# A change to a kernel

A Trainium2 kernel in raw Bass. Each change is traced through the code before it is run; then its result is given, and at the end why.

## The inputs

From the reference program:

~~~python
kernel_name = 'mk_gnn_ffn_d4_gnn_r16_9f5d5f'
~~~

The reference program's inputs, by name, type and shape:

~~~text
x: float32 [625, 768]
src: int32 [10000]
dst: int32 [10000]
edge_type_3: int32 [10000]
node_type_3: int32 [625]
L0_gnn_t: float32 []
L0_gnn_W1: float32 [768, 1536]
L0_gnn_b1: float32 [1536]
L0_gnn_bn_gamma: float32 [1536]
L0_gnn_bn_beta: float32 [1536]
L0_gnn_bn_mean: float32 [1536]
L0_gnn_bn_var: float32 [1536]
L0_gnn_W2: float32 [1536, 768]
L0_gnn_b2: float32 [768]
L0_ffn_gate_w: float32 [8, 768]
L0_ffn_w1: float32 [8, 768, 192]
L0_ffn_b1: float32 [8, 192]
L0_ffn_w2: float32 [8, 192, 768]
L0_ffn_b2: float32 [8, 768]
L1_gnn_W1: float32 [768, 768]
L1_gnn_b1: float32 [768]
L1_gnn_W2: float32 [768, 768]
L1_gnn_b2: float32 [768]
L1_ffn_router_w: float32 [8, 768]
L1_ffn_w1: float32 [8, 128, 768]
L1_ffn_w2: float32 [8, 768, 128]
L2_gnn_W1: float32 [1024, 768]
L2_gnn_att_src1: float32 [8, 128]
L2_gnn_att_dst1: float32 [8, 128]
L2_gnn_b1: float32 [1024]
L2_gnn_W2: float32 [768, 1024]
L2_gnn_att_src2: float32 [1, 768]
L2_gnn_att_dst2: float32 [1, 768]
L2_gnn_b2: float32 [768]
L2_ffn_slot_params: float32 [768, 8, 4]
L2_ffn_scale: float32 []
L2_ffn_W_down: float32 [8, 768, 96]
L2_ffn_b_down: float32 [8, 96]
L2_ffn_W_up: float32 [8, 96, 768]
L2_ffn_b_up: float32 [8, 768]
L3_gnn_node_emb: float32 [3, 128]
L3_gnn_w_rel1: float32 [3, 896, 896]
L3_gnn_w_root1: float32 [896, 896]
L3_gnn_b1: float32 [896]
L3_gnn_w_rel2: float32 [3, 896, 768]
L3_gnn_w_root2: float32 [896, 768]
L3_gnn_b2: float32 [768]
L3_gnn_w_rel3: float32 [3, 768, 768]
L3_gnn_w_root3: float32 [768, 768]
L3_gnn_b3: float32 [768]
L3_ffn_gate_w: float32 [8, 768]
L3_ffn_w1: float32 [8, 768, 192]
L3_ffn_b1: float32 [8, 192]
L3_ffn_w2: float32 [8, 192, 768]
L3_ffn_b2: float32 [8, 768]
~~~

## The kernel

This version passes the check below. Parts that the changes do not touch are left out, as marked.

~~~python
import numpy as np
import concourse.bass as bass
import concourse.mybir as mybir
from concourse.alu_op_type import AluOpType as ALU
from contextlib import ExitStack
f32, f32r = mybir.dt.float32, mybir.dt.float32r
bf16, i16, i32, u32 = mybir.dt.bfloat16, mybir.dt.int16, mybir.dt.int32, mybir.dt.uint32
ACT = mybir.ActivationFunctionType
AX = mybir.AxisListType
P = 128
NODES, D = 625, 768
NT, TN = 5, 125
NP = NODES + 1
CH = [(0, 314), (314, 312)]
KD = D // P
EDGES = 10000
ET = EDGES // TN
HALF = NP // 2
FRACTION = 2.0 ** -12
SPAN = 16
SPANS = ET // SPAN
assert SPAN * SPANS == ET and SPAN * TN < 2048
ROUNDER = 1.5 * 2.0 ** 23
TYPE_DIM = 128
D1 = D + TYPE_DIM
K1 = D1 // P
RELS = 3
EXPERTS = 8
HEADS, HEAD_DIM = 8, 128
SLOTS = 32
# ... lines 31 to 37 stand in the diff
UP_UNITS = dict(g0=12, f0=12, f1=8, f3=12)
# ... lines 39 to 53 left out
FIRST_UNIT, at = {}, 0
for kind, key in SEQ_A + SEQ_B + SEQ_C:
# ... lines 56 to 60 left out
COLS, at = {}, 0
# ... lines 62 to 67 left out
def plan_groups():
    groups = []
    where = {}
    def add(label, idx, sem, value):
        where[label, idx] = len(groups)
        groups.append((sem, value))
    def several(label, n, sem, first=0, per=1):
# ... lines 75 to 95 left out
    def rows(c):
        for i in range(2):
            add("g2p_asT", 2 * c + i, "g2p_asT_read", 2 * c + i + 1)
        for i in range(4):
# ... lines 100 to 115 stand in the diff
    several("g0_xT", 2 * NT, "g0_xT_copied")
# ... lines 117 to 139 left out
    attention_groups("g2p", HEADS)
# ... lines 141 to 157 left out
    for key, k in (("g3a", K1), ("g3b", K1), ("g3c", KD)):
# ... lines 159 to 168 left out
def families():
    table = {}
    def family(kind, totals):
        base = 0
        for layer, total in totals:
            table[layer + "_" + kind] = (kind, base)
            base += total
    def each(layers, total):
        return [(s, total) for s in layers.split()]
# ... lines 178 to 181 left out
        for layer in "f0_x f1_x g2_x f2_x g3a_h g3b_h g3c_h f3_x".split():
# ... lines 183 to 186 left out
    family("T_pad", each("g0_x f0_x f1_x g2_x f2_x g3a_h g3b_h g3c_h f3_x", 2))
    for layer in "g0_x f0_x f1_x g2_x f2_x g3a_h g3b_h g3c_h f3_x".split():
# ... lines 189 to 195 stand in the diff
    family("bias_full", [("g0", 16), ("f0", 64), ("g1", 16), ("g1b", 16), ("g2", 16), ("f2", 16), ("g3a", 16),
                         ("g3b", 16), ("g3c", 16), ("f3", 64)])
# ... lines 198 to 201 left out
    for kind in ("rounded", "whole", "counted"):
        family(kind, each("A R0 R1", SPANS * NT))
    family("whole_added", each("A R0 R1", (SPANS - 1) * NT))
# ... lines 205 to 211 stand in the diff
        family(kind, [("g2p", n * HEADS), ("g2q", n)])
    family("asT_read", [("g2p", 8), ("g2q", 2)])
# ... lines 214 to 217 left out
def network(nc, x_in, edges_in, wa, wb, wc, cols_in, bias_in, rows_in, att_in, scalars_in, w_down_in,
            w_up_in, emb_in, types_in, out):
    ctx = ExitStack()
    with ctx:
        sems = {}
        def S(event):
            name = FAMILY.get(event, (event, 0))[0]
            if name not in sems:
                sems[name] = ctx.enter_context(nc.semaphore(name))
            return sems[name]
        def E(event, count):
            return S(event), count + FAMILY.get(event, (event, 0))[1]
# ... lines 230 to 241 left out
        def at_(name, shape, dt, off):
            return nc.alloc_sbuf_tensor_at(name, shape, dt, offset=off)
# ... lines 244 to 246 left out
        XT = region(2 * up32(K1 * NP * 4) + 64)
        HT = region(2 * 12 * NP * 4)
        NM = region(2 * NT * D1 * 4)
        xt_lo_off = XT + up32(K1 * NP * 4)
# ... lines 251 to 253 left out
        nm_hi = at_("nm_hi", [TN, NT, D1], f32r, NM)
        nm_lo = at_("nm_lo", [TN, NT, D1], f32r, NM + NT * D1 * 4)
        xn = at_("xn", [TN, NT, D], f32, HT)
        e_hi = at_("e_hi", [TN, NT, D], f32r, HT + 15360)
        e_lo = at_("e_lo", [TN, NT, D], f32r, HT + 30720)
        acc = at_("acc", [TN, NT, D1], f32, HT)
        rel = at_("rel", [TN, RELS, NT, NP], f32r, HT + 17920)
# ... lines 261 to 267 left out
        HD = HEAD_DIM + 2
        h1 = at_("h1", [TN, NT, HEADS, HD], f32, NM)
# ... lines 270 to 273 left out
        prob = [at_(f"prob{i}", [TN, NT, NP], f32, XT + i * up32(NT * NP * 4)) for i in range(2)]
        uB = [at_(f"uB{i}", [TN, 2, NP], f32, XT + 2 * up32(NT * NP * 4) + i * up32(2 * NP * 4)) for i in range(2)]
# ... lines 276 to 278 left out
        sp_hi = at_("sp_hi", [P, KD, SLOTS], f32r, XT + up32(KD * NP * 4))
        sp_lo = at_("sp_lo", [P, KD, SLOTS], f32r, xt_lo_off + up32(KD * NP * 4))
        adj = new("adj", [TN, NT, NP], f32r)
# ... lines 282 to 311 left out
        sp_tmp = at_("sp_tmp", [P, KD, SLOTS], f32, tmp_off)
        used_small = [0]
        def sm(n):
            a = used_small[0]
            used_small[0] += n
            assert used_small[0] <= SMALL
            return small[:, a:a + n]
        stats, moments, rstd = sm(NT * 12), sm(NT * 2), sm(NT)
        t_col, slot_scale, tiny, rounder, unrounder = (sm(1) for _ in range(5))
        dinv, rel_inv = sm(NT), sm(RELS * NT)
        peak, peak_all = sm(8), sm(2)
        bn_s, bn_b = sm(12), sm(12)
        iota8, rel_index = sm(8), sm(1)
        logit8, prob8, hot8, top8, idx8f = (sm(NT * 8) for _ in range(5))
# ... lines 326 to 332 stand in the diff
        asT = at_("asT", [2, NP], f32, gat_small)
        uT = at_("uT", [HEADS, NP], f32, gat_small + up32(NP * 4))
        vT = at_("vT", [HEADS, NP], f32, gat_small + 2 * up32(NP * 4))
        assert gat_small + 3 * up32(NP * 4) <= NM + 2 * NT * D1 * 4
        head_sel = at_("head_sel", [HEADS, HEADS, P], f32, ht_lo_off + 8 * NP * 4)
        uv = at_("uv", [TN, 2, NT, 8], f32, ht_lo_off + 8 * NP * 4 + 4096)
        asB = at_("asB", [TN, 2, NP], f32, tmp_off)
        mean = at_("mean", [TN, 2, NT, HEAD_DIM], f32, tmp_off)
# ... lines 341 to 347 left out
        def f2_new(name, shape):
            off = f2s[0]
            f2s[0] += up32(int(np.prod(shape[1:])) * 4)
            assert f2s[0] <= NM + 2 * NT * D1 * 4
            return at_(name, shape, f32, off)
# ... lines 353 to 355 left out
        logitsT, combineT = f2_new("logitsT", [SLOTS, NP]), f2_new("combineT", [SLOTS, NP])
        tildeT = f2_new("tildeT", [P, KD, SLOTS])
# ... lines 358 to 370 stand in the diff
        whole_parts = {"A": at_("whole_parts_A", [TN, NT, HALF], f32, HT + 52224),
                       "R": at_("whole_parts_R", [TN, NT, HALF], f32, xt_lo_off)}
# ... lines 373 to 377 left out
        def bank(label, i):
            return banks[WHERE[label, i] % 8]
        def col(name, i=None):
            a, b = COLS[name]
            return cols[:, a:b] if i is None else cols[:, a + i:a + i + 1]
        def await_group(engine, label, i):
            engine.wait_ge(*E("group_closed", WHERE[label, i] + 1))
        def f(ap):
            return ap.bitcast(f32)
# ... lines 387 to 501 left out
        def _(act):
            done = [0]
            def link(ins):
                done[0] += 1
                ins.then_inc(S("act_step"), 1)
                act.wait_ge(*E("act_step", done[0]))
# ... lines 508 to 514 left out
            def root_of_variance(s):
                act.wait_ge(*E(s + "_var", 1))
                act.activation(rstd[0:TN], rstd[0:TN], ACT.Sqrt).then_inc(S(s + "_std"), 1)
            def xT_high(label, k):
                for i in range(2 * NT):
                    n, (a, b) = i // 2, ((0, 4), (4, k))[i % 2]
                    await_group(act, label, i)
# ... lines 522 to 530 stand in the diff
                    ft, (c0, cn) = i // 2, CH[i % 2]
# ... lines 532 to 573 left out
            def expert_layer(s, tiles, func, biased):
                root_of_variance(s)
                xT_high(s + "_xT", KD)
                for c, (c0, cn) in enumerate(CH):
                    await_group(act, s + "_routerT", c)
                    act.activation(router_T[:, c0:c0 + cn], bank(s + "_routerT", c)[0:EXPERTS, 0:cn], ACT.Copy
                                   ).then_inc(S(s + "_routerT_read"), 1)
                act.wait_ge(*E(s + "_shifted", 1))
                act.activation(prob8[0:TN], prob8[0:TN], ACT.Exp).then_inc(S(s + "_exp"), 1)
                hidden(s, tiles, func, (lambda m: dict(bias=col(s + "_b1", m))) if biased else (lambda m: {}),
                       s + "_weighted")
# ... lines 585 to 617 left out
            for i in range(2 * NT):
                n, (a, b) = i // 2, ((0, 4), (4, KD))[i % 2]
                await_group(act, "g0_xT", i)
                act.activation(xT_full[:, a:b, n * TN:(n + 1) * TN],
                               bank("g0_xT", i)[:, 0:(b - a) * TN].rearrange("p (k n) -> p k n", n=TN),
                               ACT.Copy).then_inc(S("g0_xT_copied"), 1)
# ... lines 624 to 637 left out
            act.activation(dinv[0:TN], dinv[0:TN], ACT.Sqrt).then_inc(S("g1_dinv"), 1)
# ... lines 639 to 642 left out
            expert_layer("f0", 12, ACT.Gelu, True)
# ... lines 644 to 650 stand in the diff
            for i in range(2 * NT):
# ... lines 652 to 671 left out
            def attention(layer, heads):
                act.wait_ge(*E(layer + "_max_done", NT * heads))
                def head_out(h):
                    for i, (a, b) in enumerate(((0, 4), (4, NT))):
# ... lines 676 to 678 left out
                        act.activation(head_T[:, a * TN:b * TN], bank("g2p_outT", 2 * h + i)[:, 0:(b - a) * TN],
# ... lines 680 to 702 stand in the diff
            act.wait_ge(*E("g2p_scores", 8 * 2 * NT))
            act.dma_start(att[:, :, 0:D], att_in[2:4, 0:D].unsqueeze(0).to_broadcast([TN, 2, D])
                          ).then_inc(S("g2q_att_full"), 16)
            for i in range(2 * NT):
                n, c = i % NT, i // NT
                await_group(act, "g2b", i)
                act.activation(h2[:, n, c * 384:(c + 1) * 384], bank("g2b", i)[0:TN, 0:384], ACT.Copy
# ... lines 710 to 719 stand in the diff
            xT_high("f2_xT", KD)
# ... lines 721 to 731 left out
            fill_bias("g3a_bias_full", 4, D1)
# ... lines 733 to 746 stand in the diff
                    act.wait_ge(*E("g3a_acc", 2 * NT))
# ... lines 748 to 755 left out
        def _(dve):
            done = [0]
            def link(ins):
                done[0] += 1
                ins.then_inc(S("dve_step"), 1)
                dve.wait_ge(*E("dve_step", done[0]))
# ... lines 762 to 768 stand in the diff
                            last = node_stats(n, c)
                    link(last)
                for n in range(NT):
                    last = dve.bn_aggr(moments[0:TN, 2 * n:2 * n + 2], stats[0:TN, 12 * n:12 * n + 12])
                link(last)
                TS(rstd[0:TN], moments[0:TN].rearrange("p (n k) -> p n k", k=2)[:, :, 1], LN_EPS, None, ALU.add
# ... lines 775 to 780 stand in the diff
            def add_bias(s, n_cols=D):
# ... lines 782 to 788 left out
            def xT_low_half(label, k):
                clear_pad(label + "_pad")
                for i in range(2 * NT):
# ... lines 792 to 794 left out
                    TT(xT_lo[:, a:b, at], bank(label, i)[:, 0:(b - a) * TN].rearrange("p (k n) -> p k n", n=TN),
                       f(xT_hi[:, a:b, at]), ALU.subtract).then_inc(S(label + "_low"), 1)
            def nodes_low(width, src, high, low):
                for n in range(NT):
# ... lines 799 to 805 stand in the diff
                TT(dst_place[:], dst_place[:], edge[:, 1], ALU.add).then_inc(S("dst_split"), 1)
                TS(dst_adds[:], dst_adds[:], FRACTION - 1.0, 1.0, ALU.mult, ALU.add).then_inc(S("dst_split"), 1)
                dve.wait_ge(*E("dst_split", 3 * (sweeps[0][0] != "A") + 3))
                def hot(label, source, t, k):
                    TS(src_hot[:, k], iota[:, 0:NODES], source[:, bass.ds(t, 1)], None, ALU.is_equal
                       ).then_inc(S(label + "_hot"), 1)
                    TS(dst_hot[:, k], iota[:, 0:HALF + 1], dst_place[:, bass.ds(t, 1)], dst_adds[:, bass.ds(t, 1)],
                       ALU.is_equal, ALU.mult).then_inc(S(label + "_hot"), 1)
                def settle(label, target, span):
                    for s in range(NT):
                        i = span * NT + s
                        dve.wait_ge(*E(label + "_rounded", i + 1))
                        if span and (i >= NT + 4 or label == "R1"):
                            dve.wait_ge(*E(label + "_fraction_added", max(0, min(i - NT - 3, (SPANS - 2) * NT))))
                            if i - 4 >= (SPANS - 1) * NT:
                                dve.wait_ge(*E(label + "_fraction_summed", i - 3 - (SPANS - 1) * NT))
                        dst = fraction_parts[:, i % 4] if span else target[:, s, HALF:NP]
                        STT(dst, rounded[:, i % 2], -ROUNDER, bank(label, i)[0:TN, 0:HALF],
                            ALU.add, ALU.subtract).then_inc(S(label + "_counted"), 1)
# ... lines 825 to 829 left out
                for n, (label, source, target, span) in enumerate(spans):
                    first, used = span * SPAN, span * (SPAN - 1)
                    for t in range(OSLOTS):
                        if n:
                            before, last = spans[n - 1][0], spans[n - 1][3]
                            if t < OSLOTS - 1:
                                dve.wait_ge(*E(before + "_hot_used", last * (SPAN - 1) + SPAN - OSLOTS + t + 1))
                            else:
                                await_group(dve, before, last * NT + NT - 1)
                        hot(label, source, first + t, t)
# ... lines 840 to 845 stand in the diff
                            hot(label, source, q * OSLOTS + (first + k), k)
# ... lines 847 to 854 left out
            def add_to_nodes(s, label, factor=None, between=None):
                for i in range(2 * NT):
# ... lines 857 to 861 left out
                    else:
                        STT(x[:, n, at], bank(label, i)[0:TN, 0:384], factor[0:TN, n:n + 1], x[:, n, at],
                            ALU.mult, ALU.add).then_inc(S(s + "_x"), 1)
# ... lines 865 to 952 left out
            def expert_layer(s, tiles, measured=True):
                layer_norm(s, lambda n: xn[:, n], measured)
                dve.memset(cpad[:], 0.0).then_inc(S(s + "_cpad_clear"), 1)
                dve.memset(f(cT_hi[:, NODES:NP]), 0.0).then_inc(S(s + "_cT_pad"), 1)
                dve.memset(f(cT_lo[:, NODES:NP]), 0.0).then_inc(S(s + "_cT_pad"), 1)
                xT_low_half(s + "_xT", KD)
                route(s)
                hidden_low(s, tiles, True)
                add_to_nodes(s, s + "_down")
# ... lines 962 to 1007 left out
            for j in range(2 * KD + 1):
                if j < 2 * KD:
                    (c0, cn), ft = CH[j % 2], j // 2
                    at, T, R = slice(c0, c0 + cn), tmp[:, j % 2, 0:cn], tmp[:, 2 + j % 2, 0:cn]
                    dve.wait_ge(*E("g0_den_read", j + 1))
                    link(dve.reciprocal(R, R))
                    TT(T, bank("g0_num", j)[:, 0:cn], R, ALU.mult).then_inc(S("g0_num_read"), 1)
# ... lines 1015 to 1026 left out
            dve.reciprocal(dinv[0:TN], dinv[0:TN]).then_inc(S("g1_deg_ready"), 1)
            for s in range(NT):
                at = slice(s * TN, (s + 1) * TN)
                TT(adj[:, s, at], f(adj[:, s, at]), ident[0:TN, 0:TN], ALU.add).then_inc(S("self_loops"), 1)
            dve.wait_ge(*E("g0_residual", 2 * NT))
            dve.memset(bias8[:], 0.0).then_inc(S("f0_rows_clear"), 1)
# ... lines 1033 to 1043 stand in the diff
            messages_low("g1a", "g1a_agg", KD)
            dve.wait_ge(*E("g1b_bias_full", 16))
            for i in range(2 * NT + 1):
                if i < 2 * NT:
# ... lines 1048 to 1050 left out
                    STT(xn[:, n, at], bank("g1a", i)[0:TN, 0:384], dinv[0:TN, n:n + 1], bias[:, at],
                        ALU.mult, ALU.add).then_inc(S("g1a_read"), 1)
# ... lines 1053 to 1055 left out
                if i >= 1:
# ... lines 1057 to 1059 left out
                    TT(nm_lo[:, n, at], xn[:, n, at], f(nm_hi[:, n, at]), ALU.subtract).then_inc(S("g1b_nodes_low"), 1)
            messages_low("g1b", "g1b_agg", KD)
            await_group(dve, "g1b_agg", 2 * KD - 1)
            for s in range(NT):
                at = slice(s * TN, (s + 1) * TN)
                TT(adj[:, s, at], f(adj[:, s, at]), ident[0:TN, 0:TN], ALU.subtract).then_inc(S("no_self_loops"), 1)
# ... lines 1066 to 1075 left out
            dve.tensor_copy(head_sel[:], ident[0:8, 0:8].unsqueeze(2).to_broadcast([8, 8, P])).then_inc(S("head_sel"), 1)
# ... lines 1077 to 1118 left out
            def attention(layer, heads):
                dve.memset(uT[:, NODES:NP], 0.0).then_inc(S(layer + "_pads"), 1)
                dve.memset(vT[:, NODES:NP], 0.0).then_inc(S(layer + "_pads"), 1)
                TS(a_src5[0:TN], a_src[0:TN], 0.2, None, ALU.mult)
                dve.wait_ge(*E(layer + "_max_done", NT * heads))
# ... lines 1124 to 1130 left out
                for i in range(4):
                    dst, (a, b) = (uT, vT)[i // 2], ((0, 4), (4, NT))[i % 2]
                    await_group(dve, layer + "_uvT", i)
# ... lines 1134 to 1172 stand in the diff
            link(dve.memset(a_dst[0:TN], 0.0))
# ... lines 1174 to 1190 left out
            dve.wait_ge(*E("g2q_scores", 2))
# ... lines 1192 to 1197 stand in the diff
                    if i % 2 == 0:
                        link(TS(sum8[0:TN, n:n + 1], bank("g2q_agg", i)[0:TN, 384:385], 1e-16, None, ALU.add))
# ... lines 1200 to 1225 stand in the diff
                    dve.wait_ge(*E("f2_squared", n))
                dve.tensor_tensor_reduce(f2_junk[:], xn[:, n], xn[:, n], 1.0, 0.0, ALU.mult, ALU.add,
# ... lines 1228 to 1231 left out
            for n in range(NT):
                TS(xn[:, n], xn[:, n], sum8[0:TN, n:n + 1], None, ALU.mult).then_inc(S("f2_unit"), 1)
            for i in range(2 * NT):
# ... lines 1235 to 1237 left out
                TT(xT_lo[:, a:b, at], bank("f2_xT", i)[:, 0:(b - a) * TN].rearrange("p (k n) -> p k n", n=TN),
                   f(xT_hi[:, a:b, at]), ALU.subtract).then_inc(S("f2_xT_low"), 1)
# ... lines 1240 to 1283 left out
            TS(type_hot[:], node_type_i[:], rel_index[0:RELS], None, ALU.is_equal).then_inc(S("type_hot"), 1)
            for n in range(NT):
                await_group(dve, "g3_emb", n)
                dve.tensor_copy(acc[:, n, D:D1], bank("g3_emb", n)[0:TN, 0:TYPE_DIM]).then_inc(S("g3_emb_low"), 1)
# ... lines 1288 to 1292 left out
            for r in range(RELS - 1):
                last = TT(rel_source[:, r], rel_source[:, r], src_plus[:], ALU.mult)
            link(last)
# ... lines 1296 to 1313 stand in the diff
                    at = slice(n * TN, (n + 1) * TN)
# ... lines 1315 to 1320 stand in the diff
                    at = slice(c * width, (c + 1) * width)
                    await_group(dve, key + "_root", i)
                    TT(acc[:, n, at], bank(key + "_root", i)[0:TN, 0:width], bias[:, at], ALU.add
                       ).then_inc(S(key + "_acc"), 1)
                for r in range(RELS):
# ... lines 1326 to 1333 left out
                    dve.wait_ge(*E(key + "_acc", 2 * NT * (r + 1)))
                    for i in range(2 * NT):
                        n, c = i % NT, i // NT
                        at = slice(c * width, (c + 1) * width)
                        await_group(dve, f"{key}_rel{r}", i)
# ... lines 1339 to 1357 stand in the diff
                g = WHERE[label, i]
                if g >= 8:
                    pe.wait_ge(*E(*GROUPS[g - 8]))
                return banks[g % 8]
            closed = [0]
            def close(ins, label, i):
                assert WHERE[label, i] == closed[0], (label, i)
                closed[0] += 1
                ins.then_inc(S("group_closed"), 1)
            def three(dst, l_hi, l_lo, r_hi, r_lo, start, stop):
# ... lines 1368 to 1378 stand in the diff
                                            ident[0:TN, 0:TN])
                    close(last, label, i)
# ... lines 1381 to 1461 left out
            def expert_layer(s, tiles, gate):
# ... lines 1463 to 1580 left out
            pe.wait_ge(*E("head_sel", 1))
# ... lines 1582 to 1589 left out
            def attention(layer, heads, product):
                pe.wait_ge(*E(layer + "_uv", 2))
                for i in range(4):
# ... lines 1593 to 1595 left out
                        last = pe.transpose(dst[0:8, (n - a) * TN:(n - a + 1) * TN], uv[:, i // 2, n], ident[0:TN, 0:TN])
# ... lines 1597 to 1624 stand in the diff
                    close(last, "g2p_outT", 2 * h + i)
# ... lines 1626 to 1642 left out
            pe.wait_ge(*E("slots_split", 1))
# ... lines 1644 to 1703 left out
            for n in range(NT):
                dst = open_bank("g3_emb", n)
                close(pe.matmul(dst[0:TN, 0:TYPE_DIM], type_hot[:, n * TN:(n + 1) * TN], emb[:], start=True, stop=True),
                      "g3_emb", n)
# ... lines 1708 to 1714 stand in the diff
                pe.wait_ge(*E(key + "_nodes_low", NT))
                for r in range(RELS):
                    if key == "g3a":
                        if r == 0:
                            pe.wait_ge(*E("last_relation", NT))
# ... lines 1720 to 1748 left out
    for key, n in feeds.items():
# ... lines 1750 to 1791 left out
~~~

## The check

Each version is built for the chip and then run in the instruction-level simulator with its race detector on. The run must end, and the outputs must be finite and agree with the reference within bounds. A version can fail by a data race, a semaphore race, a deadlock, NaN or inf, wrong values, a read of memory that it has not written, or a refusal by the build. The simulator fills memory that was never written with NaN and refuses most reads of bytes that still belong to an earlier tile.

## Change 1, to the kernel above

~~~diff
--- before.py
+++ after.py
@@ -31,7 +31,7 @@
 SLOT_H = 96
 UNIT, UNIT_WIDE = 768, 896
 RING = 3
-SMALL = 592
+SMALL = 608
 EXPERT_LAG = 5
 LN_EPS = 1e-5
 FAR = -2.0 ** 100
@@ -100,16 +100,19 @@
             add("g2p_asB", 4 * c + i, "g2p_asB_read", 4 * c + i + 1)
     def attention_groups(layer, heads):
         several(layer + "_uvT", 4, layer + "_uvT_read")
+        def broadcast(h):
+            for i in range(4):
+                add(layer + "_uvB", 4 * h + i, layer + "_uvB_read", 4 * h + i + 1)
+        broadcast(0)
         for h in range(heads + 2):
-            if h < heads:
-                for i in range(4):
-                    add(layer + "_uvB", 4 * h + i, layer + "_uvB_read", 4 * h + i + 1)
+            if layer == "g2p" and 1 <= h <= heads:
+                for i in range(2):
+                    add("g2p_agg", 2 * (h - 1) + i, "g2p_mean", 2 * (h - 1) + i + 1)
+            if h + 1 < heads:
+                broadcast(h + 1)
             if layer == "g2p" and h >= 2:
                 for i in range(2):
                     add("g2p_outT", 2 * (h - 2) + i, "g2p_relu", 2 * (h - 2) + i + 1)
-            if layer == "g2p" and 1 <= h <= heads:
-                for n in range(NT):
-                    add("g2p_agg", NT * (h - 1) + n, "g2p_mean", NT * (h - 1) + n + 1)
     add("g0_maxT", 0, "g0_max_read", 1)
     add("g0_maxB", 0, "g0_maxB_read", 1)
     sweep("A")
@@ -189,7 +192,7 @@
         table[layer + "T_pad"] = table.pop(layer + "_T_pad")
     family("activated", [("g0", 24), ("f0", 24), ("f1", 16), ("f3", 24)])
     family("weighted", [("f0", 24), ("f1", 16), ("f3", 24)])
-    family("x", each("g0 f0 g1 f1 g2 f2", 2 * NT) + [("g3", NT), ("f3", 2 * NT)])
+    family("x", each("g0 f0 g1 f1 g2 f2 g3 f3", 2 * NT))
     for kind, n in (("routed", 1), ("routerT_read", 2), ("shifted", 1), ("exp", 1), ("probs", 1), ("combine", 1), ("cT_pad", 2), ("cT_high", NT),
                     ("combineT", NT), ("cpad_clear", 1)):
         family(kind, each("f0 f1 f3", n))
@@ -205,7 +208,7 @@
     family("fraction_added", each("A R0 R1", (SPANS - 2) * NT))
     family("fraction_summed", each("A R0 R1", NT))
     family("counts_ready", each("A R0 R1", NT))
-    family("nodes", each("g3b g3c", NT))
+    family("nodes", each("g3b g3c", 2 * NT))
     family("acc", each("g3a g3b g3c", 2 * NT * FEEDS))
     for kind, n in (("asB_read", 2), ("max_done", NT), ("uvB_read", 4), ("shift", NT), ("leaky", NT), ("powers", 1),
                     ("prob", 1)):
@@ -326,7 +329,7 @@
         sum8, run8 = sm(NT), sm(8)
         sel8 = sm(SLOTS)
         a_src, a_dst, a_src5, a_max = (sm(NT * 8) for _ in range(4))
-        no_edge = sm(NT)
+        no_edge, slot_sum = sm(NT), sm(KD * 4)
         a_part = sm(NT * 4)
         idx8 = new("idx8", [P, NT * 8], u32)
         emb = at_("emb", [RELS, TYPE_DIM], f32, tmp_off + 3200)
@@ -358,13 +361,13 @@
         slot_hidden = f2_new("slot_hidden", [SLOT_H, EXPERTS, 4])
         hidden_diag = f2_new("hidden_diag", [SLOT_H, EXPERTS * 36])
         slot_out = f2_new("slot_out", [SLOTS, D])
-        slot_sum, col_peak, col_sum = f2_new("slot_sum", [P, KD * 4]), f2_new("col_peak", [TN, NT]), f2_new("col_sum", [TN, NT])
+        col_peak, col_sum = f2_new("col_peak", [TN, NT]), f2_new("col_sum", [TN, NT])
         row_peak, row_sum = f2_new("row_peak", [SLOTS, 1]), f2_new("row_sum", [SLOTS, 1])
         f2_junk = f2_new("f2_junk", [TN, D])
         node_type_i = at_("node_type_i", [RELS, NODES], i32, tmp_off)
-        types = at_("types", [TN, ET], f32, NM)
-        src_plus = at_("src_plus", [TN, ET], f32, NM + 320)
-        rel_source = at_("rel_source", [TN, RELS - 1, ET], f32, NM + 640)
+        types = at_("types", [TN, ET], f32, xt_lo_off + 6400)
+        src_plus = at_("src_plus", [TN, ET], f32, xt_lo_off + 6400 + 320)
+        rel_source = at_("rel_source", [TN, RELS - 1, ET], f32, xt_lo_off + 6400 + 640)
         rounded = at_("rounded", [TN, 2, HALF], f32, tmp_off)
         fraction_parts = at_("fraction_parts", [TN, 4, HALF], f32, tmp_off + up32(2 * HALF * 4))
         assert up32(2 * HALF * 4) + 4 * HALF * 4 <= TSLOTS * CH[0][1] * 4
@@ -522,9 +525,9 @@
                     act.activation(xT_hi[:, a:b, n * TN:(n + 1) * TN],
                                    bank(label, i)[:, 0:(b - a) * TN].rearrange("p (k n) -> p k n", n=TN),
                                    ACT.Copy).then_inc(S(label + "_high"), 1)
-            def nodes_high(full, width, src, high):
+            def nodes_high(full, width, src, high, before=0):
                 for n in range(NT):
-                    act.wait_ge(*E(full, n + 1))
+                    act.wait_ge(*E(full, before + n + 1))
                     act.activation(nm_hi[:, n, 0:width], src[:, n, 0:width], ACT.Copy).then_inc(S(high), 1)
             def messages_high(key, label, k, first=0):
                 for i in range(2 * k):
@@ -644,7 +647,7 @@
             act.wait_ge(*E("f0_x", 2 * NT))
             fill_bias("g1_bias_full", 2, D)
             root_of_variance("g1")
-            nodes_high("g1_scaled_nodes", D, xn, "g1_nodes_high")
+            nodes_high("g1_xn", D, xn, "g1_nodes_high")
             act.wait_ge(*E("g1_bias_used", 1))
             fill_bias("g1b_bias_full", 1, D)
             messages_high("g1a", "g1a_agg", KD)
@@ -680,23 +683,26 @@
                                        ACT.Relu, bias=col("g2_b1", h)).then_inc(S("g2p_relu"), 1)
                     act.wait_ge(*E("g2p_relu", 2 * h + 2))
                     act.activation(hT_hi[:, h, 0:NODES], head_T[:], ACT.Copy).then_inc(S("g2p_high"), 1)
+                def logit_parts(h):
+                    for i in range(4):
+                        c0, cn = CH[i % 2]
+                        await_group(act, layer + "_uvB", 4 * h + i)
+                        act.activation(uB[h % 2][:, i // 2, c0:c0 + cn], bank(layer + "_uvB", 4 * h + i)[0:TN, 0:cn],
+                                       ACT.Copy).then_inc(S(layer + "_uvB_read"), 1)
+                logit_parts(0)
                 for h in range(heads + 2):
-                    if h < heads:
-                        for i in range(4):
-                            c0, cn = CH[i % 2]
-                            await_group(act, layer + "_uvB", 4 * h + i)
-                            act.activation(uB[h % 2][:, i // 2, c0:c0 + cn], bank(layer + "_uvB", 4 * h + i)[0:TN, 0:cn],
-                                           ACT.Copy).then_inc(S(layer + "_uvB_read"), 1)
                     if 1 <= h <= heads:
                         act.wait_ge(*E(layer + "_leaky", NT * h))
                         act.activation(prob[(h - 1) % 2][:], prob[(h - 1) % 2][:], ACT.Exp).then_inc(S(layer + "_powers"), 1)
                     if h < heads:
                         act.wait_ge(*E(layer + "_uvB_read", 4 * h + 4))
                         if h >= 2:
-                            await_group(act, "g2p_agg", NT * (h - 2) + NT - 1)
+                            await_group(act, "g2p_agg", 2 * (h - 2) + 1)
                         for s in range(NT):
                             act.activation(prob[h % 2][:, s], uB[h % 2][:, 0], ACT.Identity,
                                            bias=a_src[0:TN, 8 * s + h:8 * s + h + 1]).then_inc(S(layer + "_shift"), 1)
+                    if h + 1 < heads:
+                        logit_parts(h + 1)
                     if layer == "g2p" and h >= 2:
                         head_out(h - 2)
             attention("g2p", HEADS)
@@ -710,10 +716,10 @@
                                ).then_inc(S("g2_h2"), 1)
             rows_broadcast("g2q", 0, 1)
             attention("g2q", 1)
+            act.wait_ge(*E("slots_squared", 1))
+            act.activation(slot_sum, slot_sum, ACT.Sqrt).then_inc(S("slots_norm"), 1)
             act.wait_ge(*E("g2_bias_used", 1))
             act.dma_start(bias8[0:8, :], rows_in[8:16, :]).then_inc(S("f2_bias_full"), 16)
-            act.wait_ge(*E("slots_squared", 1))
-            act.activation(slot_sum[:], slot_sum[:], ACT.Sqrt).then_inc(S("slots_norm"), 1)
             root_of_variance("f2")
             act.wait_ge(*E("f2_squared", NT))
             act.activation(sum8[0:TN], sum8[0:TN], ACT.Sqrt).then_inc(S("f2_norm"), 1)
@@ -733,14 +739,16 @@
             act.dma_start(node_type_i[:], types_in.to_broadcast([RELS, NODES])).then_inc(S("types_loaded"), 16)
             act.dma_start(emb[:], emb_in).then_inc(S("emb_loaded"), 16)
             root_of_variance("g3")
+            nodes_high("g3_emb_low", D1, acc, "g3a_nodes_high")
             for r in range(RELS - 1):
                 for span in range(SPANS):
                     counts(f"R{r}", rel[:, r], span)
                 second_half(f"R{r}", rel[:, r])
             for key, k, full, prev in (("g3a", K1, "g3_emb_low", None), ("g3b", K1, "g3b_nodes", "g3a"),
                                        ("g3c", KD, "g3c_nodes", "g3b")):
-                nodes_high(full, k * P, acc, key + "_nodes_high")
                 xT_high(key + "_hT", k)
+                if key != "g3a":
+                    nodes_high(full, k * P, acc, key + "_nodes_high", NT)
                 for r in range(RELS):
                     messages_high(key, f"{key}_agg{r}", k)
                 if key == "g3a":
@@ -762,7 +770,7 @@
             TT, TS, STT = dve.tensor_tensor, dve.tensor_scalar, dve.scalar_tensor_tensor
             def node_stats(n, c):
                 return dve.bn_stats(stats[0:TN, 12 * n + 6 * c:12 * n + 6 * c + 6], x[:, n, c * 384:(c + 1) * 384])
-            def layer_norm(s, dst, measured=False):
+            def layer_norm(s, dst, measured=False, factor=None):
                 if not measured:
                     for n in range(NT):
                         for c in range(2):
@@ -775,6 +783,8 @@
                    ).then_inc(S(s + "_var"), 1)
                 dve.wait_ge(*E(s + "_std", 1))
                 link(dve.reciprocal(rstd[0:TN], rstd[0:TN]))
+                if factor is not None:
+                    link(TT(rstd[0:TN], rstd[0:TN], factor[0:TN], ALU.mult))
                 for n in range(NT):
                     TS(dst(n), x[:, n], moments[0:TN, 2 * n:2 * n + 1], rstd[0:TN, n:n + 1], ALU.subtract, ALU.mult
                        ).then_inc(S(s + "_xn"), 1)
@@ -799,7 +809,7 @@
                     dve.wait_ge(*E(high, n + 1))
                     TT(nm_lo[:, n, 0:width], src[:, n, 0:width], f(nm_hi[:, n, 0:width]), ALU.subtract
                        ).then_inc(S(low), 1)
-            def one_hots(sweeps):
+            def one_hots(sweeps, behind=None):
                 link(TS(dst_adds[:], edge[:, 1], float(HALF), None, ALU.is_ge))
                 TS(dst_place[:], dst_adds[:], -float(HALF), None, ALU.mult).then_inc(S("dst_split"), 1)
                 dve.wait_ge(*E("dst_split", 3 * (sweeps[0][0] != "A") + 1))
@@ -840,6 +850,8 @@
                     if n:
                         before, _, its_target, last = spans[n - 1]
                         settle(before, its_target, last)
+                        if behind:
+                            behind(n)
                     with dve.Fori(1, SPAN // OSLOTS) as q:
                         for k in range(OSLOTS):
                             dve.wait_ge(*E(label + "_hot_used", q * OSLOTS + (k - OSLOTS + 1 + used)))
@@ -1033,11 +1045,8 @@
             hidden_low("g0", 12, False)
             add_to_nodes("g0", "g0d")
             expert_layer("f0", 12)
-            layer_norm("g1", lambda n: xn[:, n], True)
             dve.wait_ge(*E("g1_dinv", 1))
-            for n in range(NT):
-                dve.wait_ge(*E("g1_xn", n + 1))
-                TS(xn[:, n], xn[:, n], dinv[0:TN, n:n + 1], None, ALU.mult).then_inc(S("g1_scaled_nodes"), 1)
+            layer_norm("g1", lambda n: xn[:, n], True, dinv)
             nodes_low(D, xn, "g1_nodes_high", "g1_nodes_low")
             dve.wait_ge(*E("g1_bias_full", 16))
             add_bias("g1")
@@ -1134,39 +1143,42 @@
                     dve.tensor_copy(dst[:, a * TN:b * TN], bank(layer + "_uvT", i)[0:8, 0:(b - a) * TN]
                                     ).then_inc(S(layer + "_uvT_read"), 1)
                 def head_mean(h):
+                    parts = ((0, 3), (3, NT))
                     total = prob8[0:TN, NT * h:NT * h + NT]
-                    for n in range(NT):
-                        i = NT * h + n
-                        await_group(dve, "g2p_agg", i)
-                        TS(total[:, n:n + 1], bank("g2p_agg", i)[0:TN, HEAD_DIM:HEAD_DIM + 1], 1e-16, None, ALU.add
-                           ).then_inc(S("g2p_sum"), 1)
-                    dve.wait_ge(*E("g2p_sum", NT * (h + 1)))
+                    def sums(i):
+                        a, b = parts[i]
+                        return bank("g2p_agg", 2 * h + i)[0:TN, 0:(b - a) * (HEAD_DIM + 1)].rearrange(
+                            "p (n d) -> p n d", d=HEAD_DIM + 1)
+                    for i, (a, b) in enumerate(parts):
+                        await_group(dve, "g2p_agg", 2 * h + i)
+                        TS(total[:, a:b], sums(i)[:, :, HEAD_DIM], 1e-16, None, ALU.add).then_inc(S("g2p_sum"), 1)
+                    dve.wait_ge(*E("g2p_sum", 2 * h + 2))
                     link(dve.reciprocal(total, total))
                     if h >= 2:
                         await_group(dve, "g2p_outT", 2 * (h - 2) + 1)
-                    for n in range(NT):
-                        i = NT * h + n
-                        TS(mean[:, h % 2, n], bank("g2p_agg", i)[0:TN, 0:HEAD_DIM], total[:, n:n + 1], None, ALU.mult
+                    for i, (a, b) in enumerate(parts):
+                        TT(mean[:, h % 2, a:b], sums(i)[:, :, 0:HEAD_DIM],
+                           total[:, a:b].unsqueeze(2).to_broadcast([TN, b - a, HEAD_DIM]), ALU.mult
                            ).then_inc(S("g2p_mean"), 1)
                 def head_low(h):
                     dve.wait_ge(*E("g2p_high", h + 1))
                     TT(hT_lo[:, h, 0:NODES], head_T[:], f(hT_hi[:, h, 0:NODES]), ALU.subtract).then_inc(S("g2p_low"), 1)
-                for h in range(heads + 2):
+                for h in range(heads + 3):
                     if 1 <= h <= heads:
                         pr = prob[(h - 1) % 2]
                         dve.wait_ge(*E(layer + "_powers", h))
                         STT(pr[:].rearrange("p n j -> p (n j)"), pr[:].rearrange("p n j -> p (n j)"), 3.0,
                             f(adj[:]).rearrange("p n j -> p (n j)"), ALU.min, ALU.mult).then_inc(S(layer + "_prob"), 1)
+                    if layer == "g2p" and 2 <= h < heads + 2:
+                        head_mean(h - 2)
+                    if layer == "g2p" and h >= 3:
+                        head_low(h - 3)
                     if h < heads:
                         pr = prob[h % 2]
                         for s in range(NT):
                             dve.wait_ge(*E(layer + "_shift", NT * h + s + 1))
                             STT(pr[:, s], uB[h % 2][:, 1], a_src5[0:TN, 8 * s + h:8 * s + h + 1], pr[:, s],
                                 ALU.add, ALU.max).then_inc(S(layer + "_leaky"), 1)
-                    if layer == "g2p" and 1 <= h <= heads:
-                        head_mean(h - 1)
-                    if layer == "g2p" and h >= 2:
-                        head_low(h - 2)
             attention("g2p", HEADS)
             dve.wait_ge(*E("g2q_att_full", 16))
             dve.memset(a_src[0:TN], 0.0)
@@ -1192,6 +1204,23 @@
             read_source_rows("g2q", 0)
             greatest_scores("g2q", 0)
             attention("g2q", 1)
+            def kp(t):
+                return t.rearrange("d (k p) -> d k p", k=KD)
+            slots = col("slots").rearrange("d (k n p) -> d k n p", k=KD, n=EXPERTS)
+            link(TT(sp_tmp[:], col("slots").rearrange("d (k s) -> d k s", k=KD),
+                    col("slots").rearrange("d (k s) -> d k s", k=KD), ALU.mult))
+            dve.tensor_reduce(kp(slot_sum), sp_tmp[:].rearrange("d k (n p) -> d k p n", n=EXPERTS), AX.X, ALU.add
+                              ).then_inc(S("slots_squared"), 1)
+            dve.wait_ge(*E("slots_norm", 1))
+            link(TS(slot_sum, slot_sum, 1e-6, None, ALU.add))
+            link(dve.reciprocal(slot_sum, slot_sum))
+            for n in range(EXPERTS):
+                last = TT(sp_tmp[:].rearrange("d k (n p) -> d k n p", n=EXPERTS)[:, :, n], slots[:, :, n],
+                          kp(slot_sum), ALU.mult)
+            link(last)
+            link(TS(sp_tmp[:], sp_tmp[:], slot_scale, None, ALU.mult))
+            link(dve.tensor_copy(sp_hi[:], sp_tmp[:]))
+            TT(sp_lo[:], sp_tmp[:], f(sp_hi[:]), ALU.subtract).then_inc(S("slots_split"), 1)
             for n in range(NT):
                 for i, at, cn in ((2 * n, slice(384, D), 384), (2 * n + 1, slice(0, 384), 384)):
                     await_group(dve, "g2q_agg", i)
@@ -1200,26 +1229,12 @@
                         link(dve.reciprocal(sum8[0:TN, n:n + 1], sum8[0:TN, n:n + 1]))
                     STT(x[:, n, at], bank("g2q_agg", i)[0:TN, 0:cn], sum8[0:TN, n:n + 1], x[:, n, at],
                         ALU.mult, ALU.add).then_inc(S("g2_x"), 1)
-            dve.wait_ge(*E("g2_x", 2 * NT))
-            def kp(t):
-                return t.rearrange("d (k p) -> d k p", k=KD)
-            slots = col("slots").rearrange("d (k n p) -> d k n p", k=KD, n=EXPERTS)
-            link(TT(sp_tmp[:], col("slots").rearrange("d (k s) -> d k s", k=KD),
-                    col("slots").rearrange("d (k s) -> d k s", k=KD), ALU.mult))
-            dve.tensor_reduce(kp(slot_sum[:]), sp_tmp[:].rearrange("d k (n p) -> d k p n", n=EXPERTS), AX.X, ALU.add
-                              ).then_inc(S("slots_squared"), 1)
-            dve.wait_ge(*E("slots_norm", 1))
-            link(TS(slot_sum[:], slot_sum[:], 1e-6, None, ALU.add))
-            link(dve.reciprocal(slot_sum[:], slot_sum[:]))
-            for n in range(EXPERTS):
-                last = TT(sp_tmp[:].rearrange("d k (n p) -> d k n p", n=EXPERTS)[:, :, n], slots[:, :, n],
-                          kp(slot_sum[:]), ALU.mult)
+                dve.wait_ge(*E("g2_x", 2 * n + 2))
+                node_stats(n, 0)
+                last = node_stats(n, 1)
             link(last)
-            link(TS(sp_tmp[:], sp_tmp[:], slot_scale, None, ALU.mult))
-            link(dve.tensor_copy(sp_hi[:], sp_tmp[:]))
-            TT(sp_lo[:], sp_tmp[:], f(sp_hi[:]), ALU.subtract).then_inc(S("slots_split"), 1)
             clear_pad("f2_xT_pad")
-            layer_norm("f2", lambda n: xn[:, n])
+            layer_norm("f2", lambda n: xn[:, n], True)
             dve.wait_ge(*E("f2_xn", NT))
             for n in range(NT):
                 if n:
@@ -1296,18 +1311,14 @@
             for r in range(RELS - 1):
                 last = TS(rel_source[:, r], rel_source[:, r], -1.0, None, ALU.add)
             link(last)
-            one_hots([(f"R{r}", rel_source[:, r], rel[:, r]) for r in range(RELS - 1)])
-            for s in range(NT):
-                dve.wait_ge(*E("R0_whole_added", (SPANS - 1) * NT))
-                dve.wait_ge(*E("R0_counts_ready", NT))
-                TT(rel[:, 2, s], f(adj[:, s]), f(rel[:, 0, s]), ALU.subtract).then_inc(S("others"), 1)
-            for s in range(NT):
-                dve.wait_ge(*E("R1_whole_added", (SPANS - 1) * NT))
-                dve.wait_ge(*E("R1_counts_ready", s + 1))
-                dve.wait_ge(*E("others", s + 1))
-                TT(rel[:, 2, s], f(rel[:, 2, s]), f(rel[:, 1, s]), ALU.subtract).then_inc(S("last_relation"), 1)
-            nodes_low(D1, acc, "g3a_nodes_high", "g3a_nodes_low")
+            def low_nodes(n):
+                if n <= NT:
+                    dve.wait_ge(*E("g3a_nodes_high", n))
+                    TT(nm_lo[:, n - 1], acc[:, n - 1], f(nm_hi[:, n - 1]), ALU.subtract).then_inc(S("g3a_nodes_low"), 1)
+            one_hots([(f"R{r}", rel_source[:, r], rel[:, r]) for r in range(RELS - 1)], low_nodes)
             for key, k, width in (("g3a", K1, 448), ("g3b", K1, 384), ("g3c", KD, 384)):
+                if key == "g3a":
+                    dve.wait_ge(*E("R1_whole_added", (SPANS - 1) * NT))
                 clear_pad(key + "_hT_pad")
                 for i in range(2 * NT):
                     n, (a, b) = i // 2, ((0, 4), (4, k))[i % 2]
@@ -1315,6 +1326,18 @@
                     dve.wait_ge(*E(key + "_hT_high", i + 1))
                     TT(xT_lo[:, a:b, at], bank(key + "_hT", i)[:, 0:(b - a) * TN].rearrange("p (k n) -> p k n", n=TN),
                        f(xT_hi[:, a:b, at]), ALU.subtract).then_inc(S(key + "_hT_low"), 1)
+                if key == "g3a":
+                    for s in range(NT):
+                        dve.wait_ge(*E("R0_whole_added", (SPANS - 1) * NT))
+                        dve.wait_ge(*E("R0_counts_ready", NT))
+                        TT(rel[:, 2, s], f(adj[:, s]), f(rel[:, 0, s]), ALU.subtract).then_inc(S("others"), 1)
+                    for s in range(NT):
+                        dve.wait_ge(*E("R1_whole_added", (SPANS - 1) * NT))
+                        dve.wait_ge(*E("R1_counts_ready", s + 1))
+                        dve.wait_ge(*E("others", s + 1))
+                        TT(rel[:, 2, s], f(rel[:, 2, s]), f(rel[:, 1, s]), ALU.subtract).then_inc(S("last_relation"), 1)
+                else:
+                    nodes_low(k * P, acc, key + "_nodes_high", key + "_nodes_low")
                 dve.wait_ge(*E(key + "_bias_full", 16))
                 for i in range(2 * NT):
                     n, c = i % NT, i // NT
@@ -1339,19 +1362,20 @@
                         STT(acc[:, n, at], bank(f"{key}_rel{r}", i)[0:TN, 0:width],
                             rel_inv[0:TN, r * NT + n:r * NT + n + 1], acc[:, n, at], ALU.mult, ALU.add
                             ).then_inc(S(key + "_acc"), 1)
-                dve.wait_ge(*E(key + "_acc", 2 * NT * (RELS + 1)))
-                if key != "g3c":
-                    out_key, out_k = ("g3b", K1) if key == "g3a" else ("g3c", KD)
-                    for n in range(NT):
-                        TS(acc[:, n, 0:2 * width], acc[:, n, 0:2 * width], 0.0, None, ALU.max
-                           ).then_inc(S(out_key + "_nodes"), 1)
-                    nodes_low(2 * width, acc, out_key + "_nodes_high", out_key + "_nodes_low")
-                else:
-                    for n in range(NT):
-                        STT(x[:, n], acc[:, n, 0:D], 0.0, x[:, n], ALU.max, ALU.add).then_inc(S("g3_x"), 1)
-                    dve.wait_ge(*E("g3_x", NT))
+                        if r == RELS - 1:
+                            dve.wait_ge(*E(key + "_acc", 2 * NT * (r + 1) + i + 1))
+                            if key != "g3c":
+                                TS(acc[:, n, at], acc[:, n, at], 0.0, None, ALU.max
+                                   ).then_inc(S({"g3a": "g3b", "g3b": "g3c"}[key] + "_nodes"), 1)
+                            else:
+                                STT(x[:, n, at], acc[:, n, at], 0.0, x[:, n, at], ALU.max, ALU.add
+                                    ).then_inc(S("g3_x"), 1)
+                                dve.wait_ge(*E("g3_x", i + 1))
+                                last = node_stats(n, c)
+                                if i == 2 * NT - 1:
+                                    link(last)
             dve.memset(bias8[:], 0.0).then_inc(S("f3_rows_clear"), 1)
-            expert_layer("f3", 12, False)
+            expert_layer("f3", 12)
         @block.tensor
         def _(pe):
             def open_bank(label, i):
@@ -1368,11 +1392,11 @@
                 pe.matmul(dst, l_hi, r_hi, start=start, stop=False)
                 pe.matmul(dst, l_hi, r_lo, start=False, stop=False)
                 return pe.matmul(dst, l_lo, r_hi, start=False, stop=stop)
-            def transposes(label, src, k, ready):
+            def transposes(label, src, k, ready, before=0):
                 for i in range(2 * NT):
                     n, (a, b) = i // 2, ((0, 4), (4, k))[i % 2]
                     if i % 2 == 0:
-                        pe.wait_ge(*E(ready, n + 1))
+                        pe.wait_ge(*E(ready, before + n + 1))
                     dst = open_bank(label, i)
                     for j in range(a, b):
                         last = pe.transpose(dst[:, (j - a) * TN:(j - a + 1) * TN], src[:, n, j * P:(j + 1) * P],
@@ -1597,28 +1621,33 @@
                     close(last, layer + "_uvT", i)
                 pe.wait_ge(*E(layer + "_pads", 2))
                 pe.wait_ge(*E(layer + "_uvT_read", 4))
+                def broadcast(h):
+                    for i in range(4):
+                        c0, cn = CH[i % 2]
+                        dst = open_bank(layer + "_uvB", 4 * h + i)
+                        close(pe.matmul(dst[0:TN, 0:cn], head_sel[:, h, 0:TN], (uT, vT)[i // 2][:, c0:c0 + cn],
+                                        start=True, stop=True), layer + "_uvB", 4 * h + i)
+                broadcast(0)
                 for h in range(heads + 2):
-                    if h < heads:
-                        for i in range(4):
-                            c0, cn = CH[i % 2]
-                            dst = open_bank(layer + "_uvB", 4 * h + i)
-                            close(pe.matmul(dst[0:TN, 0:cn], head_sel[:, h, 0:TN], (uT, vT)[i // 2][:, c0:c0 + cn],
-                                            start=True, stop=True), layer + "_uvB", 4 * h + i)
+                    if 1 <= h <= heads:
+                        product(h - 1)
+                    if h + 1 < heads:
+                        broadcast(h + 1)
                     if heads > 1 and h >= 2:
                         turn_head(h - 2)
-                    if 1 <= h <= heads:
-                        product(h - 1)
             def head_product(h):
                 pe.wait_ge(*E("g2p_prob", h + 1))
-                for n in range(NT):
-                    dst = open_bank("g2p_agg", NT * h + n)
-                    for s in range(NT):
-                        last = pe.matmul(dst[0:TN, 0:HEAD_DIM + 1], prob[h % 2][:, s, n * TN:(n + 1) * TN],
-                                         h1[:, s, h, 0:HEAD_DIM + 1], start=s == 0, stop=s == NT - 1)
-                    close(last, "g2p_agg", NT * h + n)
+                for i, (a, b) in enumerate(((0, 3), (3, NT))):
+                    dst = open_bank("g2p_agg", 2 * h + i)
+                    for n in range(a, b):
+                        at = (n - a) * (HEAD_DIM + 1)
+                        for s in range(NT):
+                            last = pe.matmul(dst[0:TN, at:at + HEAD_DIM + 1], prob[h % 2][:, s, n * TN:(n + 1) * TN],
+                                             h1[:, s, h, 0:HEAD_DIM + 1], start=s == 0, stop=s == NT - 1)
+                    close(last, "g2p_agg", 2 * h + i)
             def turn_head(h):
                 for i, (a, b) in enumerate(((0, 4), (4, NT))):
-                    pe.wait_ge(*E("g2p_mean", NT * h + b))
+                    pe.wait_ge(*E("g2p_mean", 2 * h + 2))
                     dst = open_bank("g2p_outT", 2 * h + i)
                     for n in range(a, b):
                         last = pe.transpose(dst[:, (n - a) * TN:(n - a + 1) * TN], mean[:, h % 2, n], ident[0:TN, 0:TN])
@@ -1708,7 +1737,7 @@
             for r in range(RELS - 1):
                 count_edges(f"R{r}")
             for key, k, ready in (("g3a", K1, "g3_emb_low"), ("g3b", K1, "g3b_nodes"), ("g3c", KD, "g3c_nodes")):
-                transposes(key + "_hT", acc, k, ready)
+                transposes(key + "_hT", acc, k, ready, 0 if key == "g3a" else NT)
                 pe.wait_ge(*E(key + "_hT_pad", 2))
                 pe.wait_ge(*E(key + "_hT_low", 2 * NT))
                 down(key, key + "_root", xT_hi, xT_lo, lambda k: None)
~~~

### Trace

1. Hunks in order.
- `SMALL` goes from 592 to 608.
- `attention_groups`: `uvB` runs one head ahead, `agg` has two groups a head, and `agg` comes before `uvB`, then `outT`.
- `family("x")` gives g3 a total of 2*NT. `family("nodes")` gets 2*NT.
- `slot_sum` moves from the NM region to `sm`. `types`, `src_plus` and `rel_source` move from NM to `xt_lo_off + 6400`.
- Act: `nodes_high` gets `before`; g1 waits `g1_xn`; `logit_parts(h+1)` is issued early; the slots square root moves up; `g3a` `nodes_high` goes before the counts.
- DVE: `dinv` is folded into `rstd`; `low_nodes` goes inside `one_hots`; `head_mean` works on packed banks, one iteration later; slots work precedes the g2q reads; stats for f2 and f3 are taken in the residual loops; the relation subtraction and ReLU are placed differently.
- PE: `broadcast`, packed `head_product`, `turn_head` last, `before` in `transposes`.

2. Does the PE close groups in the planned order? Plan: B0; then per h: A(h-1), B(h+1), O(h-2). PE: `broadcast(0)`, then `product(h-1)`, `broadcast(h+1)`, `turn_head(h-2)`. For h=0 only B1; h=7: A6, O5; h=8: A7, O6; h=9: O7. Both agree. With heads=1 only B0 is planned and `product(0)` opens the separately planned g2q groups.

3. Can the bank waits deadlock? Counting from uvT: uvT 0-3, B0 4-7, B1 8-11, A0 12-13, B2 14-17, A1 18-19, B3 20-23, O0 24-25, A2 26-27, B4 28-31, O1 32-33. B3's first two groups need A0's mean; its last two need B2 read. A2 needs A1's mean. From there up to A6 the period is 8, so each of those groups waits for its own kind one head earlier.
Middle trip h=3. Act: exp(2) after leaky(2), awaits agg(1), shift(3), `logit_parts(4)`, `head_out(1)`. DVE: prob(2), `head_mean(1)`, `head_low(0)`, leaky(3). PE: A2 needs prob(2) and mean(1), then B4 needs B3 read (act h=2), then O1 needs mean(1) and relu(0). Act blocks in `logit_parts(4)` until PE passes A2; DVE's prob(2), mean(1) and low(0) need only work already issued before that. `head_out(1)` may wait for `head_low(0)`, its wait lines being left out; that is ahead of leaky(3) on DVE. No cycle.
First trip: shift(0) waits `uvB_read` 4. Last: DVE runs to h=10, giving `head_mean` 0..7 at h=2..9 and `head_low` 0..7 at h=3..10; act's `head_out` 0..7 by h=9.

4. Does the early `logit_parts(h+1)` overwrite `uB[(h+1)%2]` while DVE still reads it for head h-1? In iteration h act has already passed `act.wait_ge(*E(layer + "_leaky", NT * h))`, covering heads 0..h-1. Closed. For h=0 it is the other buffer. `prob[h%2]` is rewritten after `await_group(act, "g2p_agg", 2 * (h - 2) + 1)`, the last agg group of that head.

5. Packed `agg`. Widths 3*129=387 and 2*129=258 fit 512 fp32. Each n's accumulation ends before the next n's `start`; the Trainium skill's PSUM page says `first_mm` clears bits, not data, and no earlier n accumulates again. So finished columns survive. `sums(i)` views [125,3,129]; the sum column is [125,3] into `total[:, 0:3]`. The multiply has one PSUM input and an SBUF broadcast, output [125,3,128]: legal. `g2p_sum` rises 2 a head and is awaited at 2h+2; the bank is freed by `g2p_mean` 2h+i+1, after its sum column was read on the same engine. `turn_head` waits 2h+2, so all five n are ready. `mean[:, h%2]` is rewritten after outT of h-2 closed.

6. `sm` sum from the printed lines: stats through rstd 75, five singles 80, dinv and rel_inv 100, peaks 110, bn 134, iota8 and index 143, five of 40 make 343, sum8/run8 356, sel8 388, four of 40 make 548, no_edge 553, slot_sum 577, a_part 597. That is under 608. Any `sm` call in the left-out lines 341-347 has 11 columns to use.

7. Slots work is now ahead of the g2q agg reads. Do `sp_hi` and `sp_lo` hit live g2q data? `up32(15024)`=15040, so `sp_hi` is XT+15040..15808, inside `prob[1]` (12544..25064). `sp_lo` is XT+17536+15040=32576..33344, inside `uB[1]` (30112..35120). g2q has one head: `prob[0]` and `uB[0]` only. `prob[1]` was last read by PE for head 7, awaited in `head_mean(7)`. `sp_tmp` shares `tmp_off` with `asB`, whose g2q use lies behind the `max_done` wait in `attention`. `slot_sum` leaves NM, so it touches nothing live there. Act's wait on `slots_squared` follows its attention, and DVE produces it right after its own: no cycle.

8. f2 stats: the removed `g2_x` wait of 2*NT is replaced by `2 * n + 2` in each trip, the last being 10; `link(last)` covers the stats before `bn_aggr`.

9. g1: DVE waits `g1_dinv`, then `link(TT(rstd..., factor...))` precedes the use. Act and `nodes_low` follow `g1_xn`; (x-mean)*(rstd*dinv) equals the former product. Other users of `g1_scaled_nodes`, if any, are not printed.

10. The moved edge tiles occupy xt_lo+6400..7680. `whole_parts["R"]` is 5*313*4=6260 bytes, ending below 6400. `g3a` pad clearing reaches both: k=2 hits byte 7508 of `rel_source`, whose printed readers are earlier DVE instructions, and k=0,1 hit `whole_parts`. The added `R1_whole_added` wait of 20 closes the latter. The writer of `types` and its gate are left out; whether f2's PE reads of `xT_lo` precede it is not shown.

11. `g3a` `nodes_high` early: it waits `g3_emb_low`, produced after the `g3_emb` groups close, which PE issues after f2. So NM is free of f2 matmul readers, and `types` no longer lies there. acc's 0:D columns were written by earlier DVE instructions; the PSUM page calls the VectorE queue strict FIFO. `low_nodes` runs for n=1..5 of nine calls, so `g3a_nodes_low` reaches NT before the messages.

12. Relation loop. ReLU order is c outer, so tile n is whole at count NT+n+1, matching `before=NT` in `transposes` and `nodes_high`. acc counts: root 10, r=0 20, r=1 30, r=2 waits 30+i+1. The next root overwrites acc only after DVE has passed every hT group and `nodes_low`, which itself waits for act's `nodes_high`. In g3b act does `xT_high`, then `nodes_high`; DVE does `xT_lo`, then `nodes_low`: same order. The subtraction for `rel[:, 2]` keeps its waits and comes before DVE's root reads; PE awaits `last_relation` after root groups that DVE frees only afterwards, and nothing in the subtraction needs the PE.

13. g3c: `g3_x` rises to 10, awaited at i+1 before each `node_stats`; the last is linked, and f3 now skips its own stats. Printed lines show no other `g3_x` waiter.

14. No fault follows from the printed lines. The riskiest access is the moved edge tiles in `xT_lo`; the new `R1_whole_added` wait and DVE order close its printed side, its load gate being unseen. The next is the early `uB` write, closed by the `_leaky` wait at NT*h. The forecast is a pass.

Verdict before the run: it passes the check (chance of passing: 80 in 100).

### Result

The version failed with a data race.

~~~text
RaceCondition: Single-core race (core 0)
WRITE(acc_59) without proper synchronization with prior op READ(acc_59) which is DVE instruction #1848, but this WRITE is only synchronized with DVE instructions through #1847.
Prior Instruction I-6465 : DVE TensorTensor wait:S[nodes_high]>=21 out=[dt.float32r@nm_lo_55_set:[[4480, 125], [1, 896]]] in=[dt.float32@acc_59_set:[[4480, 125], [1, 896]], dt.float32@nm_hi_54_set:[[4480, 125], [1, 896]]] op=AluOpType.subtract  update:S[nodes_low]++1
Current Instruction I-6476 : DVE TensorTensor wait:S[group_closed]>=632 out=[dt.float32@acc_59_set:[[4480, 125], [1, 384]]] in=[dt.float32@bank7_set:[[512, 125], [1, 384]], dt.float32@bias_81_set:[[896, 125], [1, 384]]] op=AluOpType.add  update:S[acc]++1
~~~

## Trying a fix

The prior read is the `nodes_low` subtraction of `acc[:, 0, 0:896]`; its 896 columns mean `g3b`. The current write is `g3b`'s first root add, 384 columns wide, waiting for `group_closed` 632. The root group follows PE's wait for `_hT_low` 2*NT. Formerly `nodes_low` ran before the `xT_lo` subtractions, so that wait covered it. The change placed it after them: the wait now reaches DVE only through #1847, the last `xT_lo` subtraction, and #1848 is uncovered. Step 12 took having issued `nodes_low` for its completion. The repair chosen here makes the root adds wait for all NT increments of `_nodes_low`. One wait behind the call does so, serves `g3c` too and keeps the new order. `g3a` reads `acc` in `low_nodes`, before its `xT_lo` subtractions, and stays covered.

~~~diff
--- before.py
+++ after.py
@@ -1339,4 +1339,5 @@
                 else:
                     nodes_low(k * P, acc, key + "_nodes_high", key + "_nodes_low")
+                    dve.wait_ge(*E(key + "_nodes_low", NT))
                 dve.wait_ge(*E(key + "_bias_full", 16))
                 for i in range(2 * NT):
~~~

The wait covers all five reads of `acc` before any root add of `g3b` or `g3c`. PE already awaits the same event and count, and the increments come from DVE instructions issued earlier, whose `_nodes_high` waits need no root add, so no cycle arises. No space is added. A later race in the ReLU or f3 part could have been hidden, but the printed waits there look complete; the unseen load gates of the moved edge tiles ran before this point. Chance of passing: 86 in 100.

The patched version passed the check.

The run confirms that the wait behind `nodes_low` is enough; it was not run on a chip. It tested both layers together, so the need in `g3c` is unproven by itself. The forecast's "need no root add" is too broad: `g3b`'s `_nodes_high` waits for the ReLU behind `g3a`'s root adds; only the same layer's root adds are not needed. The patch cures the fault that the check reports.

## Why change 1 failed

The rule that decides the case is the checker's, as the message shows: an overwrite is ordered behind an earlier DVE instruction's read only through a wait or an explicit drain, not through program order. Before the change the PE wait supplied that order, because `nodes_low` ended the previous pass. PE's own wait for `_nodes_low` comes after `down(key, key + "_root", ...)` and so cannot help the root adds.

On a chip, harm is unlikely (not run). The Trainium skill's VectorE page has later instructions start behind earlier ones in one pipeline, and found one intervening instruction enough for a read after a write; here four stand between. The case here is a write after a read.

The trace in hindsight. Step 12 went wrong: "The next root overwrites acc only after DVE has passed every hT group and `nodes_low`, which itself waits for act's `nodes_high`." Passing an instruction is issue order. The wait on `_nodes_high` orders the Act read, not DVE's own read of `acc`. Listing what follows PE's `_hT_low` wait would have shown it: root groups close first, and `pe.wait_ge(*E(key + "_nodes_low", NT))` comes later, so nothing awaited before the root add counts `_nodes_low`. The kernel's `link` and its self-waits such as `g2_x` show that same-engine order is paid for with semaphores.

Step 10 leaned on "earlier DVE instructions" in the same way. Step 11's FIFO remark is a different case and holds: there Act waits on a later DVE increment, and the message's "through #1847" shows that such a wait covers the DVE instructions before it. Step 10's conclusion still holds, since the patched version passed with that clearing unchanged; the likely reason is that the `R1_whole_added` wait passes through PE groups that consumed the one-hots, though the instruction that raises it is not printed. Step 14 repeats "DVE order" as a closing argument, and its "No fault follows from the printed lines" is false: the late `nodes_low`, PE's `_hT_low` wait and the root adds are all printed.

To carry over. When a block is moved past the instructions whose increments another engine awaits, recompute which same-engine reads that round trip still covers before the next overwrite of the same buffer. Under this checker, program order on DVE does not close an overwrite of bytes an earlier DVE instruction reads.
